# A change to a kernel

A Trainium2 kernel in Tile for eight cores. Each change is traced through the code before it is run; then its result is given, and at the end why.

## The inputs

From the reference program:

~~~python
kernel_name = 'mk_perceiver_d1_seqx_r2_0ef1a9'
~~~

The reference program's inputs, by name, type and shape, before any split over the cores:

~~~text
x: bfloat16 [1, 512, 512]
ctx_1024: bfloat16 [1, 8192, 512]
L0_xattn_Wq: bfloat16 [512, 512]
L0_xattn_bq: bfloat16 [512]
L0_xattn_Wk: bfloat16 [512, 512]
L0_xattn_bk: bfloat16 [512]
L0_xattn_Wv: bfloat16 [512, 512]
L0_xattn_bv: bfloat16 [512]
L0_xattn_We: bfloat16 [512, 512]
L0_xattn_be: bfloat16 [512]
L0_attn_W_qkva: bfloat16 [1536, 512]
L0_attn_gamma: bfloat16 [512]
L0_ffn_gate_w: bfloat16 [16, 512]
L0_ffn_w1: bfloat16 [16, 512, 512]
L0_ffn_w2: bfloat16 [16, 512, 512]
L0_ffn_shared_gu: bfloat16 [1024, 512]
L0_ffn_shared_down: bfloat16 [512, 512]
~~~

## The kernel

This version passes the check below. Parts that the changes do not touch are left out, as marked.

~~~python
import concourse.bass as bass
import concourse.tile as tile
from concourse import mybir
BF = mybir.dt.bfloat16
F32 = mybir.dt.float32
I32 = mybir.dt.int32
ACT = mybir.ActivationFunctionType
ALU = mybir.AluOpType
AX = mybir.AxisListType
GROUPS = [list(range(8))]
SCALE = 1.0 / (32.0 ** 0.5)
LN_EPS = 1e-5
BIG = 1e26
MAGIC = float(0x5F3759DF)
TINY = LN_EPS * 1e-24 / 512.0
def input_shard_spec():
    every = ("core_a", "core_b", "hbm")
    return {
        "ctx_1024": (None, every, None),
        "L0_ffn_w1": (every, None, None),
        "L0_ffn_w2": (every, None, None),
    }
def kernel(tc, ins, outs):
# ... lines 24 to 26 left out
    with tc.sbuf_pool(name="sb", bufs=1) as sb, \
            tc.psum_pool(name="ps", bufs=1, reuse_waits="tile") as psp, \
# ... lines 29 to 31 left out
        def T(shape, dt, name):
            key = (name, *shape)
            if key not in kept:
                kept[key] = sb.tile(shape, dt, name=name)
            return kept[key]
        names = [0]
        def bank(b, shape=(128, 512)):
            names[0] += 1
            return psp.tile(list(shape), F32, name=f"b{names[0]}", offset=b * 2048)
        ring = [7]
        turn = [0]
        def ps_tile():
            turn[0] += 1
            return bank(ring[turn[0] % len(ring)])
# ... lines 46 to 57 left out
        dnT = T([128, 4, 512], BF, "dnT")
        gwT = T([128, 4, 16], BF, "gwT")
        def wslice(key, lo, hi):
            return ins[key][:, lo:hi].rearrange("(k p) e -> p k e", p=128)
        def xload(c):
            nc.sync.dma_start(out=xt[c][:], in_=x[c * 256:(c + 1) * 256, :].rearrange("(q p) d -> p q d", p=128))
# ... lines 64 to 82 left out
        identb = T([128, 128], BF, "identb")
# ... lines 84 to 90 left out
        bq, be, gam = (bcol[:, 4 * i:4 * i + 4] for i in range(3))
# ... lines 92 to 103 left out
        sel = sel2[:, 0, 0:16]
        own = T([128, 16], BF, "own")
        nc.gpsimd.tensor_copy(own[:], identb[:, bass.ds(pid * 16, 16)])
        def make_sel():
            self32 = T([128, 16], F32, "self32")
            nc.vector.tensor_reduce(out=self32[:], in_=identb[:].rearrange("p (r a) -> p a r", a=16), axis=AX.X, op=ALU.add)
            nc.vector.tensor_copy(sel, self32[:])
            nc.vector.tensor_copy(sel2[:, 1, 16:32], self32[:])
        epsb = T([128, 1], F32, "epsb")
        nc.vector.memset(epsb[:], LN_EPS)
        def warm(n, t):
            for i in range(n):
                nc.tensor.matmul(t[:, 0:128], lhsT=ones[:], rhs=ones[:], start=True, stop=True)
        def bc(ap, n=4):
            return ap.unsqueeze(1).to_broadcast([128, n, ap.shape[-1]])
# ... lines 119 to 131 left out
        def biases(t):
            nc.tensor.matmul(t[:, 0:16], lhsT=braw[:], rhs=identb[0:16, 0:16], start=True, stop=True)
            nc.vector.tensor_copy(bcol[:], t[:, 0:16])
            nc.vector.tensor_copy(bvh[:], bcol[:, 12:16])
# ... lines 136 to 139 left out
        def x_stats(c, q):
            st = T([128, 2, 6], F32, f"bn{c}")
            nc.vector.bn_stats(out=st[:, q, :], in_=xt[c][:, q, :])
            nc.vector.bn_aggr(out=mv[c][:, q, :], in_=st[:, q, :])
        def x_rstd(c):
            nc.scalar.activation(rstd[c][:], mv[c][:, :, 1], ACT.Ln, bias=epsb[:])
            nc.scalar.activation(rstd[c][:], rstd[c][:], ACT.Exp, scale=-0.5)
        def x_norm(c):
            for q in range(2):
                nc.vector.tensor_scalar(out=xn0[c][:, q, :], in0=xt[c][:, q, :], scalar1=mv[c][:, q, 0:1],
                                        scalar2=rstd[c][:, q:q + 1], op0=ALU.subtract, op1=ALU.mult)
        def x_turn(c, half, t, eng="dve"):
            for i in range(2):
                m = 2 * half + i
                for q in range(2):
                    nc.tensor.matmul(t[:, i * 256 + q * 128:i * 256 + (q + 1) * 128], lhsT=xn0[c][:, q, m * 128:(m + 1) * 128],
                                     rhs=identb[:], start=(i == 0 and q == 0), stop=(i == 1 and q == 1))
            dst = xc[c][:, 2 * half:2 * half + 2, :].rearrange("p m t -> p (m t)")
            if eng == "act":
                nc.scalar.activation(dst, t, ACT.Identity)
            else:
                nc.vector.tensor_copy(dst, t)
        def q_proj(pairs, t):
            for i, (c, g) in enumerate(pairs):
                for k in range(4):
                    nc.tensor.matmul(t[:, i * 256:(i + 1) * 256], lhsT=wq[:, k, g * 128:(g + 1) * 128], rhs=xc[c][:, k, :],
                                     start=(i == 0 and k == 0), stop=(i == len(pairs) - 1 and k == 3))
            (c, g), n = pairs[0], len(pairs)
            nc.vector.tensor_scalar(out=qT[:, g, c:c + n, :].rearrange("p c t -> p (c t)"), in0=t[:, 0:n * 256],
                                    scalar1=bq[:, g:g + 1], scalar2=None, op0=ALU.add)
        def k_proj(g, h, t, eng="dve"):
            for k in range(4):
                nc.tensor.matmul(t, lhsT=wk[:, k, g * 128:(g + 1) * 128], rhs=ctxT[h][:, k, :], start=(k == 0), stop=(k == 3))
            dst = kT[:, g, h * 512:(h + 1) * 512]
            if eng == "act":
                nc.scalar.activation(dst, t, ACT.Identity)
            else:
                nc.vector.tensor_copy(dst, t)
        def v_proj(g, h, t):
            for i in range(4):
                for k in range(4):
                    nc.tensor.matmul(t[:, i * 128:(i + 1) * 128], lhsT=ctxT[h][:, k, i * 128:(i + 1) * 128],
                                     rhs=wv[:, k, g * 128:(g + 1) * 128], start=(i == 0 and k == 0), stop=(i == 3 and k == 3))
            nc.vector.tensor_copy(vaug[:, 4 * h:4 * h + 4, 4 * g:4 * g + 4, 0:32],
                                  t.rearrange("p (i h e) -> p i h e", i=4, h=4))
# ... lines 185 to 187 left out
        rw = [T([128, 2, 16], F32, f"rw_{c}") for c in range(2)]
        r4 = [[T([128, 512], BF, f"r4_{c}_{q}") for q in range(2)] for c in range(2)]
        r5 = [[T([128, 512], BF, f"r5_{c}_{q}") for q in range(2)] for c in range(2)]
        every = [t for c in range(2) for t in (*r1[c], r2[c], r3[c], rw[c], *r4[c], *r5[c])]
        def scores(i, c, g, ktp, safe=False):
            ts = [bank(2 * ((2 * i + pr) % 3), (128, 2, 2, 256)) for pr in range(2)]
            for kt in range(2):
                for pr in range(2):
                    for hh in range(2):
                        j = 2 * pr + hh
                        ko = (2 * ktp + kt) * 128
                        nc.tensor.matmul(ts[pr][:, hh, kt, :], lhsT=kT[32 * j:32 * j + 32, g, ko:ko + 128],
                                         rhs=qT[32 * j:32 * j + 32, g, c, :], start=not safe or kt == 0, stop=not safe)
            if safe:
                for j in range(4):
                    for kt in range(2):
                        nc.tensor.matmul(ts[j // 2][:, j % 2, kt, :], lhsT=pick[32 * j:32 * j + 32, 4 * g + j, :],
                                         rhs=mT[c][32 * j:32 * j + 32, :],
                                         start=False, stop=kt == 1)
            ps = []
            for pr in range(2):
                p = pp.tile([128, 2, 2, 256], BF, name="P")
                nc.scalar.activation(p[:], ts[pr][:], ACT.Exp, scale=SCALE)
                ps.append(p)
            return ps
        def av(g, ktp, pr, p, acc):
            for kt in range(2):
                for hh in range(2):
                    j = 2 * pr + hh
                    for qc in range(2):
                        first = ktp == 0 and pr == 0 and kt == 0 and hh == 0 and qc == 0
                        last = ktp == 3 and pr == 1 and kt == 1 and hh == 1 and qc == 1
                        nc.tensor.matmul(acc[:, qc, j, :], lhsT=p[:, hh, kt, qc * 128:(qc + 1) * 128],
                                         rhs=vaug[:, 2 * ktp + kt, 4 * g + j, :], start=first, stop=last)
        def finish_group(c, g, acc, cc, sems):
            ob = T([128, 2, 2, 128], BF, f"ob{c}_{g}")
            nc.vector.tensor_copy(ob[:, :, 0, :].rearrange("p q (h e) -> p q h e", e=32), acc[:, :, :, 0:32])
            dst = ob[:, :, 1, :].rearrange("p q (h e) -> p q h e", e=32)
            if g == 3:
                nc.vector.tensor_copy(dst, acc[:, :, :, 32:33].to_broadcast([128, 2, 4, 32]))
            else:
                sb4 = T([128, 2, 4, 1], BF, f"sb4_{c}_{g}")
                nc.vector.tensor_copy(sb4[:], acc[:, :, :, 32:33])
                nc.gpsimd.tensor_copy(dst, sb4[:].to_broadcast([128, 2, 4, 32]))
            inc = cc.remote_dma_broadcast_einops(
                r1[c][g][:].rearrange("p q v e -> p (q v e)"), ob[:].rearrange("p q v e -> p (q v e)"),
                remote_sem=sems[g], rearrange="R (S a) f -> S (R a) f")
            cc.wait_inc(sems[g], inc, acquire=[r1[c][g][:]])
        an = [T([128, 4, 32], BF, f"an{c}") for c in range(2)]
        u = [T([128, 4, 32], F32, f"u{c}") for c in range(2)]
        def merge(c, gs):
            n = len(gs)
            po = ps_tile()
            for i, g in enumerate(gs):
                r = r1[c][g]
                for v in range(2):
                    for q in range(2):
                        o = (v * n + i) * 32 + 16 * q
                        nc.tensor.matmul(po[:, o:o + 16], lhsT=r[:, q, v, :], rhs=sel,
                                         start=(i == 0 and q == 0 and v == 0), stop=(i == n - 1 and q == 1 and v == 1))
            w = n * 32
            rs = T([128, w], F32, f"rS{c}_{gs[0]}")
            sl = slice(gs[0], gs[-1] + 1)
            nc.vector.reciprocal(rs[:], po[:, w:2 * w])
            nc.vector.tensor_tensor(out=an[c][:, sl, :].rearrange("p g t -> p (g t)"), in0=po[:, 0:w], in1=rs[:], op=ALU.mult)
            nc.vector.tensor_tensor(out=u[c][:, sl, :].rearrange("p g t -> p (g t)"), in0=po[:, w:2 * w], in1=rs[:], op=ALU.max)
        xb = [T([128, 4, 2, 16], F32, f"xb{c}") for c in range(2)]
        xbc = [T([128, 4, 32], F32, f"xbc{c}") for c in range(2)]
        xbh = T([128, 4, 2, 32], BF, "xbh")
        wem = T([128, 4, 128], BF, "wem")
        def own_x(t):
            for m in range(4):
                for k in range(4):
                    nc.tensor.matmul(t[:, 256 + m:257 + m], lhsT=we[:, k, m * 128:(m + 1) * 128], rhs=bvh[:, k:k + 1],
                                     start=(m == 0 and k == 0), stop=False)
            for c in range(2):
                for m in range(4):
                    for q in range(2):
                        o = ((c * 4 + m) * 2 + q) * 16
                        nc.tensor.matmul(t[:, o:o + 16], lhsT=xt[c][:, q, m * 128:(m + 1) * 128], rhs=own[:],
                                         start=False, stop=(o == 240))
            nc.vector.tensor_tensor(out=be2[:], in0=t[:, 256:260], in1=be, op=ALU.add)
            for c in range(2):
                nc.vector.tensor_tensor(out=xb[c][:].rearrange("p m q a -> p m (q a)"),
                                        in0=t[:, c * 128:(c + 1) * 128].rearrange("p (m s) -> p m s", m=4),
                                        in1=be2[:].unsqueeze(2).to_broadcast([128, 4, 32]), op=ALU.add)
                nc.vector.tensor_copy(xbh[:, :, c, :], xb[c][:].rearrange("p m q a -> p m (q a)"))
        def centre_x(t):
            for m in range(4):
                nc.tensor.matmul(t[:, 0:64], lhsT=ones[:], rhs=xbh[:, m].rearrange("p c t -> p (c t)"), start=(m == 0), stop=(m == 3))
            for c in range(2):
                nc.vector.tensor_tensor(out=xbc[c][:], in0=xb[c][:].rearrange("p m q a -> p m (q a)"),
                                        in1=bc(t[:, c * 32:(c + 1) * 32]), op=ALU.subtract)
        def we_mean(g):
            s = T([128, 1], F32, f"wes{g}")
            nc.vector.tensor_reduce(out=s[:], in_=we[:, g, :], axis=AX.X, op=ALU.add)
            nc.vector.tensor_scalar(out=wem[:, g, :], in0=s[:].to_broadcast([128, 128]), scalar1=-1.0 / 512.0, scalar2=None,
                                    op0=ALU.mult)
        eps2 = {}
        for tag, val in (("a", TINY * 2.0 ** 42), ("f", LN_EPS)):
            eps2[tag] = T([128, 1], F32, "eps2" + tag)
            nc.vector.memset(eps2[tag][:], val)
        ln21 = T([128, 1], F32, "ln21")
        nc.vector.memset(ln21[:], 21.0 * 0.6931471805599453)
        def out_proj(c, gs, xp, first, last):
            for g in gs:
                for m in range(4):
                    wm = we[:, g, m * 128:(m + 1) * 128]
                    a = an[c][:, g, :]
                    nc.tensor.matmul(xp[:, m * 32:(m + 1) * 32], lhsT=wm, rhs=a, start=(first and g == gs[0] and m == 0), stop=False)
                    nc.tensor.matmul(xp[:, m * 32:(m + 1) * 32], lhsT=wem[:, g, :], rhs=a, start=False, stop=(last and m == 3 and g == gs[-1]))
        def out_plain(c, xq):
            for g in range(4):
                for m in range(4):
                    nc.tensor.matmul(xq[:, m * 32:(m + 1) * 32], lhsT=we[:, g, m * 128:(m + 1) * 128], rhs=an[c][:, g, :],
                                     start=(g == 0 and m == 0), stop=(g == 3 and m == 3))
        X = [{}, {}]
        def v3(ap):
            return ap.rearrange("p (m t) -> p m t", m=4)
        def inv_std(c, tag, st):
            rs = T([128, 32], F32, f"rs{tag}{c}")
            if c == 0 and tag == "a":
                v = T([128, 32], F32, f"v{tag}{c}")
                nc.vector.tensor_scalar(out=v[:], in0=st[:, 0:32], scalar1=0.0 if tag == "a" else LN_EPS, scalar2=TINY,
                                        op0=ALU.add, op1=ALU.max)
                rsqrt(rs[:], v[:], 32, f"{tag}{c}")
            else:
                up = 2.0 ** 42 if tag == "a" else 1.0
                nc.scalar.activation(rs[:], st[:, 0:32], ACT.Ln, scale=up, bias=eps2[tag][:])
                nc.scalar.activation(rs[:], rs[:], ACT.Exp, scale=-0.5, bias=ln21[:] if tag == "a" else 0.0)
            return rs
        def square_mean(c, tag, d):
            sq = T([128, 4, 32], BF, f"sq{tag}{c}")
            nc.vector.tensor_tensor(out=sq[:], in0=d[:], in1=d[:], op=ALU.mult)
            X[c]["sq" + tag] = sq
        def mean_mm(src):
            st = ps_tile()
            for m in range(4):
                nc.tensor.matmul(st[:, 0:32], lhsT=ones[:], rhs=src[:, m], start=(m == 0), stop=(m == 3))
            return st
        def s1_first(c, gs):
            X[c]["xp"] = ps_tile()
            out_proj(c, gs, X[c]["xp"], True, gs[-1] == 3)
        def s1_last(c):
            d = X[c]["d"] = T([128, 4, 32], F32, f"d{c}")
            nc.vector.tensor_tensor(out=d[:], in0=v3(X[c]["xp"][:, 0:128]), in1=xbc[c][:], op=ALU.add)
            square_mean(c, "a", d)
        def s2(c):
            d = X[c]["d"]
            st = mean_mm(X[c]["sqa"])
            rs = inv_std(c, "a", st)
            xn = X[c]["xn"] = T([128, 4, 32], BF, f"xn{c}")
            nc.vector.scalar_tensor_tensor(out=xn[:], in0=bc(rs[:]), scalar=TINY ** -0.5, in1=d[:], op0=ALU.min, op1=ALU.mult)
        def s2_x1(c):
            x1 = X[c]["x1"] = T([128, 4, 32], F32, f"x1_{c}")
            xq = ps_tile()
            out_plain(c, xq)
            nc.vector.tensor_tensor(out=x1[:], in0=v3(xq[:, 0:128]), in1=xb[c][:].rearrange("p m q a -> p m (q a)"), op=ALU.add)
        def s3(c, cc, sems):
            for _ in s3_parts(c, cc, sems):
                pass
        def s3_parts(c, cc, sems):
            xn = X[c]["xn"]
            if len(ring) > 2:
                ha, hv, hq = (ps_tile()[:, 0:128] for _ in range(3))
            else:
                hp = ps_tile()
                ha, hv, hq = (hp[:, i * 128:(i + 1) * 128] for i in range(3))
            for j, (h, e0) in enumerate(((ha, 8), (hv, 4), (hq, 0))):
                if j == 2 and c == 0:
                    yield
                for i in range(4):
                    for k in range(4):
                        lone = len(ring) > 2
                        nc.tensor.matmul(h[:, i * 32:(i + 1) * 32], lhsT=wqg[:, k, (e0 + i) * 128:(e0 + i + 1) * 128], rhs=xn[:, k, :],
                                         start=(i == 0 and k == 0 and (lone or j == 0)),
                                         stop=(i == 3 and k == 3 and (lone or j == 2)))
            tz = T([128, 4, 2, 16], F32, f"tz{c}")
            a, a0 = az[c], a0z[c]
# ... lines 367 to 369 left out
            tv = tz[:].rearrange("p m q t -> p (m q) t")
            nc.vector.tensor_scalar(out=a[:, :, 1:16], in0=tv[:, :, 1:16], scalar1=0.5, scalar2=0.5, op0=ALU.mult, op1=ALU.add)
            nc.vector.tensor_scalar(out=a0[:, :, 0:1], in0=tv[:, :, 0:1], scalar1=0.5, scalar2=0.5, op0=ALU.mult, op1=ALU.add)
            a2 = a[:].rearrange("p s t -> p (s t)")
            nc.vector.tensor_tensor_scan(out=yl, data0=a2, data1=hv,
                                         initial=0.0, op0=ALU.mult, op1=ALU.add)
            nc.vector.tensor_tensor_scan(out=pl, data0=a2, data1=a0[:].rearrange("p s t -> p (s t)"),
                                         initial=0.0, op0=ALU.mult, op1=ALU.add)
            cy = T([128, 16], F32, f"cy{c}")
            nc.vector.tensor_copy(cy[:], ypl[:].rearrange("p v (s t) -> p (v s) t", t=16)[:, :, 15])
            inc = cc.remote_dma_broadcast_einops(r2[c][:], cy[:], remote_sem=sems[4], repeat="R p f -> S p R f")
            cc.wait_inc(sems[4], inc, acquire=[r2[c][:]])
            X[c]["gate"] = pl, yl, hq
            if c == 0:
                s3_tail(c)
        def s3_tail(c):
            pl, yl, hq = X[c]["gate"]
            x1 = X[c]["x1"]
            nc.vector.tensor_tensor(out=yl, in0=yl, in1=hq, op=ALU.mult)
            nc.vector.tensor_tensor(out=pl, in0=pl, in1=hq, op=ALU.mult)
            nc.vector.tensor_tensor(out=yl, in0=yl, in1=x1[:].rearrange("p m t -> p (m t)"), op=ALU.add)
            X[c]["pl"], X[c]["yl"] = pl, yl
            if c == 1:
                nc.vector.tensor_copy(yaz[1][:, :, 0], carry[0][:, :, 16])
        def s4(c):
            pa, ya = paz[c], yaz[c]
            rr = r2[c][:].rearrange("p r (v m q) -> p v m q r", v=2, m=4, q=2)
            nc.vector.tensor_copy(pa[:, :, 1:17].rearrange("p m (q r) -> p m q r", q=2), rr[:, 0])
            nc.vector.tensor_copy(ya[:, :, 1:17].rearrange("p m (q r) -> p m q r", q=2), rr[:, 1])
            nc.vector.tensor_tensor_scan(out=carry[c][:].rearrange("p m s -> p (m s)"),
                                         data0=pa[:].rearrange("p m s -> p (m s)"),
                                         data1=ya[:].rearrange("p m s -> p (m s)"),
                                         initial=0.0, op0=ALU.mult, op1=ALU.add)
            x2 = X[c]["x2"] = T([128, 4, 32], F32, f"x2_{c}")
            mine = carry[c][:, :, 0:16].rearrange("p m (q r) -> p m q r", q=2)[:, :, :, bass.ds(pid, 1)]
            nc.vector.tensor_tensor(out=x2[:].rearrange("p m (q t) -> p m q t", q=2),
                                    in0=X[c]["pl"].rearrange("p (m q t) -> p m q t", m=4, q=2),
                                    in1=mine.to_broadcast([128, 4, 2, 16]), op=ALU.mult)
            yl = v3(X[c]["yl"])
            x2h = X[c]["x2h"] = T([128, 4, 32], BF, f"x2h{c}")
            nc.vector.tensor_tensor(out=x2h[:], in0=x2[:], in1=yl, op=ALU.add)
            nc.vector.tensor_tensor(out=x2[:], in0=x2[:], in1=yl, op=ALU.add)
        def s5(c, between=lambda: None):
            x2 = X[c]["x2"]
            mt = mean_mm(X[c]["x2h"])
            between()
            d3 = X[c]["d3"] = T([128, 4, 32], F32, f"d{c}")
            nc.vector.tensor_tensor(out=d3[:], in0=x2[:], in1=bc(mt[:, 0:32]), op=ALU.subtract)
            square_mean(c, "f", d3)
            x2l = X[c]["x2l"] = T([128, 4, 32], BF, f"x2l{c}")
            nc.gpsimd.tensor_tensor(out=x2l[:], in0=x2[:], in1=X[c]["x2h"][:], op=ALU.subtract)
        def s6(c, cc, sems, between=lambda: None):
            d3 = X[c]["d3"]
            st = mean_mm(X[c]["sqf"])
            between()
            rs = inv_std(c, "f", st)
            xf = X[c]["xf"] = T([128, 4, 32], F32, f"xf{c}")
            xh = X[c]["xh"] = T([128, 4, 32], BF, f"xh{c}")
            nc.vector.tensor_tensor(out=xh[:], in0=d3[:], in1=bc(rs[:]), op=ALU.mult)
            inc = cc.remote_dma_broadcast_einops(r3[c][:].rearrange("p r m t -> p r (m t)"), xh[:].rearrange("p m t -> p (m t)"),
                                                 remote_sem=sems[5], repeat="R p f -> S p R f")
            cc.wait_inc(sems[5], inc, acquire=[r3[c][:]])
            nc.vector.tensor_tensor(out=xf[:], in0=d3[:], in1=bc(rs[:]), op=ALU.mult)
        def s7_router(c):
            xf = X[c]["xf"]
            lg = ps_tile()
            for k in range(4):
                nc.tensor.matmul(lg[0:32, 0:16], lhsT=xf[:, k, :], rhs=gwf[:, k, :], start=(k == 0), stop=(k == 3))
            t8 = T([32, 8], F32, f"t8{c}")
            lgs = T([32, 16], F32, f"lgs{c}")
            nc.vector.tensor_copy(lgs[:], lg[0:32, 0:16])
            nc.vector.max(out=t8[:], in_=lgs[:])
            nm = T([32, 1], F32, f"nm{c}")
            nc.vector.tensor_scalar(out=nm[:], in0=t8[:, 0:1], scalar1=-1.0, scalar2=None, op0=ALU.mult)
            ex = T([32, 16], F32, f"ex{c}")
            X[c]["router"] = lgs, t8, nm, ex
        def s7_exp(c):
            lgs, t8, nm, ex = X[c]["router"]
            nc.scalar.activation(ex[:], lgs[:], ACT.Exp, bias=nm[:])
        def s7_weights(c, cc, sems):
            lgs, t8, nm, ex = X[c]["router"]
            wt = T([32, 16], F32, f"wt{c}")
            ws = T([32, 1], F32, f"ws{c}")
            nc.vector.scalar_tensor_tensor(out=wt[:], in0=lgs[:], scalar=t8[:, 3:4], in1=ex[:], op0=ALU.is_ge, op1=ALU.mult)
            nc.vector.tensor_reduce(out=ws[:], in_=wt[:], axis=AX.X, op=ALU.add)
            nc.vector.reciprocal(ws[:], ws[:])
            nc.vector.tensor_scalar(out=wt[:], in0=wt[:], scalar1=ws[:, 0:1], scalar2=None, op0=ALU.mult)
            inc = cc.remote_dma_broadcast_einops(rw[c][:], wt[:], remote_sem=sems[6], repeat="R (q a) f -> S (R a) q f",
                                                 sizes={"a": 16})
            cc.wait_inc(sems[6], inc, acquire=[rw[c][:]])
        def s7_shared(c):
            xh = X[c]["xh"]
            gp = ps_tile()
            for i in range(8):
                for k in range(4):
                    nc.tensor.matmul(gp[:, i * 32:(i + 1) * 32], lhsT=guT[:, k, i * 128:(i + 1) * 128], rhs=xh[:, k, :],
                                     start=(i == 0 and k == 0), stop=(i == 7 and k == 3))
            X[c]["gp"] = gp
        def s7_sh(c):
            gp = X[c]["gp"]
            sg = T([128, 128], F32, f"sg{c}")
            sh = X[c]["sh"] = T([128, 4, 32], BF, f"sh{c}")
            nc.scalar.activation(sg[:], gp[:, 0:128], ACT.Silu)
            nc.vector.tensor_tensor(out=sh[:].rearrange("p m t -> p (m t)"), in0=sg[:], in1=gp[:, 128:256], op=ALU.mult)
        def s8(c, n, t=None):
            e, i2 = divmod(n, 2)
            if n == 0:
                X[c]["hid"] = T([128, 2, 4, 256], BF, f"hid{c}")
            h = ps_tile() if t is None else t
            for i in range(2):
                for k in range(4):
                    io = (2 * i2 + i) * 128
                    nc.tensor.matmul(h[:, i * 256:(i + 1) * 256], lhsT=w1T[e][:, k, io:io + 128],
                                     rhs=r3[c][:, :, k, :].rearrange("p r (q a) -> p q r a", a=16),
                                     start=(i == 0 and k == 0), stop=(i == 1 and k == 3))
            X[c]["h", n] = h
        def s8_hid(c, n):
            e, i2 = divmod(n, 2)
            nc.scalar.activation(X[c]["hid"][:, e, 2 * i2:2 * i2 + 2].rearrange("p i t -> p (i t)"), X[c]["h", n][:], ACT.Silu)
        def s9_w(c):
            wmy = X[c]["wmy"] = T([128, 2, 2], F32, f"wmy{c}")
            nc.vector.tensor_copy(wmy[:], rw[c][:, :, bass.ds(pid * 2, 2)])
        def s9(c, q, e):
            hid = X[c]["hid"]
            o = X[c]["o", q, e] = ps_tile()
            for i in range(4):
                nc.tensor.matmul(o[:], lhsT=hid[:, e, i, 128 * q:128 * q + 128], rhs=w2T[e][:, i, :],
                                 start=(i == 0), stop=(i == 3))
        def s9_scale(c, q):
            o0 = X[c]["o0", q] = pp.tile([128, 512], F32, name="s")
            nc.scalar.activation(o0[:], X[c]["o", q, 0][:], ACT.Identity, scale=X[c]["wmy"][:, q, 0:1])
        def s9_send(c, q, cc, sems):
            pt = T([128, 512], BF, f"pt{c}_{q}")
            nc.vector.scalar_tensor_tensor(out=pt[:], in0=X[c]["o", q, 1][:], scalar=X[c]["wmy"][:, q, 1:2],
                                           in1=X[c]["o0", q][:], op0=ALU.mult, op1=ALU.add)
            inc = cc.remote_dma_broadcast_einops(r4[c][q][:], pt[:], remote_sem=sems[7 + q], rearrange="R (S a) f -> S (R a) f")
            cc.wait_inc(sems[7 + q], inc, acquire=[r4[c][q][:]])
        def s10x(c):
            fp = X[c]["fp"] = bank(6 + c)
            for m in range(4):
                for part in ("x2h", "x2l"):
                    nc.tensor.matmul(fp[0:32, m * 128:(m + 1) * 128], lhsT=X[c][part][:, m, :], rhs=identb[:],
                                     start=(m == 0 and part == "x2h"), stop=False)
        def s10d(c, ks=range(4)):
            fp = X[c]["fp"]
            for i in ks:
                nc.tensor.matmul(fp[0:32, :], lhsT=X[c]["sh"][:, i, :], rhs=dnT[:, i, :], start=False, stop=(i == 3))
            if 3 in ks:
                res = X[c]["res"] = T([32, 512], F32, f"res{c}")
                nc.scalar.activation(res[:], fp[0:32, :], ACT.Identity)
        def s11(c, q, cc, sems):
            fp = ps_tile()
            fo = T([32, 512], BF, f"fo{c}_{q}")
            nc.tensor.matmul(fp[0:32, :], lhsT=sel2[:, q, :], rhs=r4[c][q][:], start=True, stop=True)
            nc.vector.tensor_tensor(out=fo[:], in0=fp[0:32, :], in1=X[c]["res"][:], op=ALU.add)
            inc = cc.remote_dma_broadcast_einops(r5[c][q][:], fo[16 * q:16 * q + 16, :], remote_sem=sems[9 + q], repeat="R a f -> S (R a) f")
            cc.wait_inc(sems[9 + q], inc, acquire=[r5[c][q][:]])
            nc.sync.dma_start(out=out[0, c * 256 + q * 128:c * 256 + (q + 1) * 128, :], in_=r5[c][q][:])
        okb = [T([128, 128], BF, f"ok{c}") for c in range(2)]
        cnt = T([128, 1], F32, "cnt")
        rc = T([128, 8], F32, "rc")
        flag = T([128, 1], I32, "flag")
        def guard(c):
            nc.gpsimd.tensor_scalar(out=okb[c][:], in0=u[c][:].rearrange("p g t -> p (g t)"), scalar1=BIG, scalar2=None,
                                    op0=ALU.is_le)
        def guard_send(cc, sem):
            t = ps_tile()
            for c in range(2):
                nc.tensor.matmul(t[:, 0:128], lhsT=ones[:], rhs=okb[c][:], start=c == 0, stop=c == 1)
            junk = T([128, 128], F32, "junk")
            nc.scalar.activation(junk[:], t[:, 0:128], ACT.Identity, accum_out=cnt[:])
            inc = cc.remote_dma_broadcast_einops(rc[:].unsqueeze(2), cnt[:], remote_sem=sem, repeat="R p f -> S p R f")
            cc.wait_inc(sem, inc, acquire=[rc[:]])
        def guard_read():
            n = 8
            while n > 1:
                n //= 2
                nc.gpsimd.tensor_tensor(out=rc[:, 0:n], in0=rc[:, 0:n], in1=rc[:, n:2 * n], op=ALU.add)
            nc.gpsimd.tensor_scalar(out=flag[:], in0=rc[:, 0:1], scalar1=511.9, scalar2=None, op0=ALU.is_lt)
        def row_max(cc, sem):
            mx = T([128, 4, 16], F32, "mx")
# ... lines 551 to 553 left out
            for cq in range(4):
                c, qc = divmod(cq, 2)
                for hd in range(16):
                    g, j = divmod(hd, 4)
                    for h in range(2):
                        t = ps_tile()
                        nc.tensor.matmul(t[:], lhsT=qT[32 * j:32 * j + 32, g, c, qc * 128:(qc + 1) * 128],
                                         rhs=kT[32 * j:32 * j + 32, g, h * 512:(h + 1) * 512], start=True, stop=True)
                        nc.vector.tensor_reduce(out=m2[:, h:h + 1], in_=t[:], axis=AX.X, op=ALU.max)
                    nc.vector.tensor_tensor(out=mx[:, cq, hd:hd + 1], in0=m2[:, 0:1], in1=m2[:, 1:2], op=ALU.max)
            inc = cc.remote_dma_broadcast_einops(rm[:], mx[:].rearrange("p c h -> p (c h)"), remote_sem=sem,
                                                 repeat="R p f -> S p R f")
            cc.wait_inc(sem, inc, acquire=[rm[:]])
            nc.vector.tensor_reduce(out=gm[:], in_=rm[:].rearrange("p r f -> p f r"), axis=AX.X, op=ALU.max)
            g3 = gm[:].rearrange("p (c h) -> p c h", c=4)
# ... lines 569 to 591 left out
        steps = [(c, g, ktp) for c, g in order for ktp in range(4)]
        wt_ = bank(6)
        x_stats(0, 0)
        x_stats(0, 1)
# ... lines 596 to 598 left out
        x_stats(1, 1)
        warm(55, wt_)
        x_turn(0, 0, bank(0)[:])
        x_turn(0, 1, bank(1)[:], eng="act")
        x_rstd(1)
        biases(bank(2))
        k_proj(0, 0, bank(4)[:], eng="act")
        x_norm(1)
        q_proj([(0, 0)], bank(3))
        x_turn(1, 0, bank(5)[:])
        x_turn(1, 1, bank(4)[:])
        for k in range(4):
            nc.gpsimd.tensor_scalar(out=wqg[:, k, :], in0=wqg[:, k, :], scalar1=gam[:, k:k + 1], scalar2=None, op0=ALU.mult)
        nc.gpsimd.tensor_copy(gwf[:], gwT[:])
        with tc.collective(replica_groups=GROUPS, shared_outs=[t[:] for t in (rc, *every)], sems=23) as cc:
            sems = [cc.sems[0:11], cc.sems[11:22]]
            P = {}
            acc = {}
            def do_av(i, pr):
                c, g, ktp = steps[i]
                if (c, g) not in acc:
                    acc[c, g] = bank(6, (128, 2, 4, 33))
                av(g, ktp, pr, P[i][pr], acc[c, g])
                if ktp == 3 and pr == 1:
                    finish_group(c, g, acc[c, g], cc, sems[c])
            s0, s1 = sems
            gates = s3_parts(0, cc, s0)
            plan = [
                (50, lambda: merge(0, [0, 1, 2])),
                (53, lambda: merge(0, [3])),
                (54, lambda: (s1_first(0, [0, 1, 2, 3]), s1_last(0))),
                (55.5, lambda: s2(0)),
                (56, lambda: s2_x1(0)),
                (58, lambda: next(gates)),
                (59, lambda: next(gates, None)),
                (63, lambda: merge(1, [0, 1, 2])),
            ]
            dve = {18: make_sel, 19: lambda: we_mean(0), 20: lambda: we_mean(1), 21: lambda: we_mean(2), 22: lambda: we_mean(3)}
            n = len(steps)
            ring[:] = [6]
            def place(h):
                while plan and plan[0][0] <= h:
                    plan.pop(0)[1]()
            for i in range(n + 1):
                if i < n:
                    c, g, ktp = steps[i]
                    P[i] = scores(i, c, g, ktp)
                    place(2 * i - 0.5)
                if i >= 1:
                    do_av(i - 1, 0)
                turned = i >= 1 and steps[i - 1][2] == 3
                if turned:
                    do_av(i - 1, 1)
                if i == 3:
                    nc.scalar.preload_act_table_set("exp_and_others")
                if i in beside:
                    fn, *args = beside[i]
                    fn(*args, ps_tile()[:])
                else:
                    place(2 * i)
                if i == 0:
                    ring[:] = [7]
                if i >= 1 and not turned:
                    do_av(i - 1, 1)
                place(2 * i + 1)
                if i in dve:
                    dve[i]()
            assert not plan
            LN, SILU = "natural_log_exp_and_others", "silu_and_others"
            ring[:] = [0, 1, 2, 3, 4, 5]
            turn[0] = -1
            nc.scalar.preload_act_table_set(LN)
            s1_first(1, [0, 1, 2])
            s4(0)
            idle = bank(7)
            warm(12, idle)
            s5(0)
            warm(8, idle)
            s6(0, cc, s0, lambda: (merge(1, [3]), warm(10, idle)))
            out_proj(1, [3], X[1]["xp"], False, True)
            s1_last(1)
            s7_router(0)
            s7_shared(0)
            s7_exp(0)
            guard(0)
            s2(1)
            s7_weights(0, cc, s0)
            nc.scalar.preload_act_table_set(SILU)
            s10x(0)
            s3(1, cc, s1)
            s7_sh(0)
            s8(0, 0)
            s8_hid(0, 0)
            s2_x1(1)
            s8(0, 1)
            s8_hid(0, 1)
            s8(0, 2)
            s8_hid(0, 2)
            nc.scalar.preload_act_table_set(LN)
            guard(1)
            s3_tail(1)
            s9_w(0)
            s8(0, 3, bank(7))
            s4(1)
            s5(1, lambda: s9(0, 0, 0))
            s6(1, cc, s1, lambda: s9(0, 1, 0))
            s9_scale(0, 0)
            s9_scale(0, 1)
            s7_router(1)
            s10d(0)
            s7_shared(1)
            s7_exp(1)
            nc.scalar.preload_act_table_set(SILU)
            s8_hid(0, 3)
            s7_sh(1)
            s7_weights(1, cc, s1)
            guard_send(cc, cc.sems[22])
            s10x(1)
            s8(1, 0)
            s8_hid(1, 0)
            s9(0, 0, 1)
            s9_send(0, 0, cc, s0)
            s9(0, 1, 1)
            s9_send(0, 1, cc, s0)
            guard_read()
            s8(1, 1)
            s8_hid(1, 1)
            s11(0, 0, cc, s0)
            s8(1, 2)
            s8_hid(1, 2)
            s8(1, 3)
            s8_hid(1, 3)
            s9_w(1)
            s9(1, 0, 0)
            s9_scale(1, 0)
            s11(0, 1, cc, s0)
            s9(1, 1, 0)
            s9_scale(1, 1)
            s9(1, 0, 1)
            s9_send(1, 0, cc, s1)
            s10d(1)
            s9(1, 1, 1)
            s9_send(1, 1, cc, s1)
            s11(1, 0, cc, s1)
            s11(1, 1, cc, s1)
        redo = nc.values_load(flag[0:1, 0:1], min_val=0, max_val=1, skip_runtime_bounds_check_because="a comparison's result")
        with tc.If(redo > 0):
            with tc.collective(replica_groups=GROUPS, shared_outs=[t[:] for t in (rm, *every)], sems=23) as cc:
                sems = [cc.sems[0:11], cc.sems[11:22]]
                ring[:] = [7]
                row_max(cc, cc.sems[22])
                for c in range(2):
                    sm = sems[c]
                    X[c] = {}
                    for g in range(4):
                        ac = bank(6, (128, 2, 4, 33))
                        for ktp in range(4):
                            ps = scores(ktp, c, g, ktp, safe=True)
                            for pr in range(2):
                                av(g, ktp, pr, ps[pr], ac)
                        finish_group(c, g, ac, cc, sm)
                    ring[:] = [0, 1, 2, 3, 4, 5]
                    merge(c, [0, 1, 2, 3])
                    s1_first(c, [0, 1, 2, 3])
                    s1_last(c)
                    s2(c)
                    s2_x1(c)
                    s3(c, cc, sm)
                    if c == 1:
                        s3_tail(c)
                    s4(c)
                    s5(c)
                    s6(c, cc, sm)
                    s7_shared(c)
                    s7_sh(c)
                    s7_router(c)
                    s7_exp(c)
                    s7_weights(c, cc, sm)
                    s9_w(c)
                    for n in range(4):
                        s8(c, n)
                        s8_hid(c, n)
                    for q in range(2):
                        for e in range(2):
                            s9(c, q, e)
                        s9_scale(c, q)
                        s9_send(c, q, cc, sm)
                    s10x(c)
                    s10d(c)
                    for q in range(2):
                        s11(c, q, cc, sm)
                    ring[:] = [7]
~~~

## The check

Each version is built for the chip and then run in the instruction-level simulator with its race detector on. The run must end, and the outputs must be finite and agree with the reference within bounds. A version can fail by a data race, a semaphore race, a deadlock, NaN or inf, wrong values, a read of memory that it has not written, or a refusal by the build. The simulator fills memory that was never written with NaN and refuses most reads of bytes that still belong to an earlier tile. Tile gives a tile its slot at its first write; tiles of one tag take their slots in the order in which the code first writes them, while other ready work may be reordered; a deadlock over slots is found when the kernel is built. The race detector takes semaphore waits and drains, with what follows from them, as order. Queue order serves between TensorE's matmuls and transposes, except in the row-tile case below; on another engine it does not order a compute instruction's write after an earlier compute instruction's read, whatever the distance. It also counts as data races, when nothing orders them, two engines on one PSUM bank and 32-partition quadrant, reads included; two matmuls from different row tiles of one tiling mode into one bank and quadrant; and two Pool instructions in which different Q7 cores both read or both write the same 16 partitions, the cores being counted from each operand's start partition. A wait on an engine's compute instruction covers its earlier compute instructions. Most reads of SBUF or PSUM bytes last written under another tensor's name are refused, padding included.

## Change 1, to the kernel above

~~~diff
--- before.py
+++ after.py
@@ -223,7 +223,9 @@
             ob = T([128, 2, 2, 128], BF, f"ob{c}_{g}")
             nc.vector.tensor_copy(ob[:, :, 0, :].rearrange("p q (h e) -> p q h e", e=32), acc[:, :, :, 0:32])
             dst = ob[:, :, 1, :].rearrange("p q (h e) -> p q h e", e=32)
-            if g == 3:
+            if g == 3 and c == 1:
+                nc.scalar.activation(dst, acc[:, :, :, 32:33].to_broadcast([128, 2, 4, 32]), ACT.Identity)
+            elif g == 3:
                 nc.vector.tensor_copy(dst, acc[:, :, :, 32:33].to_broadcast([128, 2, 4, 32]))
             else:
                 sb4 = T([128, 2, 4, 1], BF, f"sb4_{c}_{g}")
@@ -235,7 +237,8 @@
             cc.wait_inc(sems[g], inc, acquire=[r1[c][g][:]])
         an = [T([128, 4, 32], BF, f"an{c}") for c in range(2)]
         u = [T([128, 4, 32], F32, f"u{c}") for c in range(2)]
-        def merge(c, gs):
+        X = [{}, {}]
+        def merge(c, gs, split=False):
             n = len(gs)
             po = ps_tile()
             for i, g in enumerate(gs):
@@ -248,6 +251,11 @@
             w = n * 32
             rs = T([128, w], F32, f"rS{c}_{gs[0]}")
             sl = slice(gs[0], gs[-1] + 1)
+            X[c]["po", gs[0]] = po, rs, w, sl
+            if not split:
+                merge_rows(c, gs[0])
+        def merge_rows(c, g0):
+            po, rs, w, sl = X[c]["po", g0]
             nc.vector.reciprocal(rs[:], po[:, w:2 * w])
             nc.vector.tensor_tensor(out=an[c][:, sl, :].rearrange("p g t -> p (g t)"), in0=po[:, 0:w], in1=rs[:], op=ALU.mult)
             nc.vector.tensor_tensor(out=u[c][:, sl, :].rearrange("p g t -> p (g t)"), in0=po[:, w:2 * w], in1=rs[:], op=ALU.max)
@@ -301,7 +309,6 @@
                 for m in range(4):
                     nc.tensor.matmul(xq[:, m * 32:(m + 1) * 32], lhsT=we[:, g, m * 128:(m + 1) * 128], rhs=an[c][:, g, :],
                                      start=(g == 0 and m == 0), stop=(g == 3 and m == 3))
-        X = [{}, {}]
         def v3(ap):
             return ap.rearrange("p (m t) -> p m t", m=4)
         def inv_std(c, tag, st):
@@ -325,8 +332,8 @@
             for m in range(4):
                 nc.tensor.matmul(st[:, 0:32], lhsT=ones[:], rhs=src[:, m], start=(m == 0), stop=(m == 3))
             return st
-        def s1_first(c, gs):
-            X[c]["xp"] = ps_tile()
+        def s1_first(c, gs, t=None):
+            X[c]["xp"] = ps_tile() if t is None else t
             out_proj(c, gs, X[c]["xp"], True, gs[-1] == 3)
         def s1_last(c):
             d = X[c]["d"] = T([128, 4, 32], F32, f"d{c}")
@@ -416,8 +423,6 @@
             d3 = X[c]["d3"] = T([128, 4, 32], F32, f"d{c}")
             nc.vector.tensor_tensor(out=d3[:], in0=x2[:], in1=bc(mt[:, 0:32]), op=ALU.subtract)
             square_mean(c, "f", d3)
-            x2l = X[c]["x2l"] = T([128, 4, 32], BF, f"x2l{c}")
-            nc.gpsimd.tensor_tensor(out=x2l[:], in0=x2[:], in1=X[c]["x2h"][:], op=ALU.subtract)
         def s6(c, cc, sems, between=lambda: None):
             d3 = X[c]["d3"]
             st = mean_mm(X[c]["sqf"])
@@ -504,25 +509,47 @@
                                            in1=X[c]["o0", q][:], op0=ALU.mult, op1=ALU.add)
             inc = cc.remote_dma_broadcast_einops(r4[c][q][:], pt[:], remote_sem=sems[7 + q], rearrange="R (S a) f -> S (R a) f")
             cc.wait_inc(sems[7 + q], inc, acquire=[r4[c][q][:]])
-        def s10x(c):
-            fp = X[c]["fp"] = bank(6 + c)
+        def s10(c):
+            dp = ps_tile()
             for m in range(4):
-                for part in ("x2h", "x2l"):
-                    nc.tensor.matmul(fp[0:32, m * 128:(m + 1) * 128], lhsT=X[c][part][:, m, :], rhs=identb[:],
-                                     start=(m == 0 and part == "x2h"), stop=False)
-        def s10d(c, ks=range(4)):
-            fp = X[c]["fp"]
-            for i in ks:
-                nc.tensor.matmul(fp[0:32, :], lhsT=X[c]["sh"][:, i, :], rhs=dnT[:, i, :], start=False, stop=(i == 3))
-            if 3 in ks:
-                res = X[c]["res"] = T([32, 512], F32, f"res{c}")
-                nc.scalar.activation(res[:], fp[0:32, :], ACT.Identity)
+                for i in range(4):
+                    nc.tensor.matmul(dp[:, m * 32:(m + 1) * 32], lhsT=dnT[:, i, m * 128:(m + 1) * 128], rhs=X[c]["sh"][:, i, :],
+                                     start=(m == 0 and i == 0), stop=(m == 3 and i == 3))
+            x3 = X[c]["x2"]
+            nc.vector.tensor_tensor(out=x3[:], in0=x3[:], in1=v3(dp[:, 0:128]), op=ALU.add)
+            hi = X[c]["hi"] = T([128, 4, 32], BF, f"hi{c}")
+            lo = X[c]["lo"] = T([128, 4, 32], BF, f"lo{c}")
+            nc.gpsimd.tensor_copy(hi[:], x3[:])
+            nc.gpsimd.tensor_tensor(out=lo[:], in0=x3[:], in1=hi[:], op=ALU.subtract)
+        def s10_turn(c, t, toks, last):
+            n = len(toks)
+            for m in range(4):
+                for part in ("hi", "lo"):
+                    nc.tensor.matmul(t[0:n, m * 128:(m + 1) * 128], lhsT=X[c][part][:, m, toks[0]:toks[0] + n], rhs=identb[:],
+                                     start=(m == 0 and part == "hi"), stop=last and m == 3 and part == "lo")
+        def s10_res(c):
+            t = ps_tile()
+            s10_turn(c, t, range(32), True)
+            res = X[c]["res"] = T([32, 512], F32, f"res{c}")
+            nc.scalar.activation(res[:], t[0:32, :], ACT.Identity)
+        def s11_ready(c, q):
+            t = X[c]["fp", q] = ps_tile()
+            s10_turn(c, t, range(16 * q, 16 * q + 16), False)
+        def s11_sum(c, q, cc, sems):
+            t = X[c]["fp", q]
+            fo = T([16, 512], BF, f"fs{c}_{q}")
+            nc.tensor.matmul(t[0:16, :], lhsT=sel, rhs=r4[c][q][:], start=False, stop=True)
+            nc.vector.tensor_copy(fo[:, 0:256], t[0:16, 0:256])
+            nc.scalar.activation(fo[:, 256:512], t[0:16, 256:512], ACT.Identity)
+            s11_out(c, q, fo[:], cc, sems)
         def s11(c, q, cc, sems):
             fp = ps_tile()
             fo = T([32, 512], BF, f"fo{c}_{q}")
             nc.tensor.matmul(fp[0:32, :], lhsT=sel2[:, q, :], rhs=r4[c][q][:], start=True, stop=True)
             nc.vector.tensor_tensor(out=fo[:], in0=fp[0:32, :], in1=X[c]["res"][:], op=ALU.add)
-            inc = cc.remote_dma_broadcast_einops(r5[c][q][:], fo[16 * q:16 * q + 16, :], remote_sem=sems[9 + q], repeat="R a f -> S (R a) f")
+            s11_out(c, q, fo[16 * q:16 * q + 16, :], cc, sems)
+        def s11_out(c, q, fo, cc, sems):
+            inc = cc.remote_dma_broadcast_einops(r5[c][q][:], fo, remote_sem=sems[9 + q], repeat="R a f -> S (R a) f")
             cc.wait_inc(sems[9 + q], inc, acquire=[r5[c][q][:]])
             nc.sync.dma_start(out=out[0, c * 256 + q * 128:c * 256 + (q + 1) * 128, :], in_=r5[c][q][:])
         okb = [T([128, 128], BF, f"ok{c}") for c in range(2)]
@@ -631,7 +658,8 @@
                 (56, lambda: s2_x1(0)),
                 (58, lambda: next(gates)),
                 (59, lambda: next(gates, None)),
-                (63, lambda: merge(1, [0, 1, 2])),
+                (63, lambda: merge(1, [0, 1, 2], split=True)),
+                (64, lambda: s4(0)),
             ]
             dve = {18: make_sel, 19: lambda: we_mean(0), 20: lambda: we_mean(1), 21: lambda: we_mean(2), 22: lambda: we_mean(3)}
             n = len(steps)
@@ -667,45 +695,45 @@
             LN, SILU = "natural_log_exp_and_others", "silu_and_others"
             ring[:] = [0, 1, 2, 3, 4, 5]
             turn[0] = -1
+            idle = bank(5)
+            ring[:] = [0, 1, 2, 3, 4]
             nc.scalar.preload_act_table_set(LN)
-            s1_first(1, [0, 1, 2])
-            s4(0)
-            idle = bank(7)
-            warm(12, idle)
             s5(0)
+            merge_rows(1, 0)
             warm(8, idle)
-            s6(0, cc, s0, lambda: (merge(1, [3]), warm(10, idle)))
+            s6(0, cc, s0, lambda: s1_first(1, [0, 1, 2], bank(6)))
+            s7_router(0)
+            merge(1, [3])
+            s7_exp(0)
+            s7_shared(0)
             out_proj(1, [3], X[1]["xp"], False, True)
+            ring[:] = [0, 1, 2, 3, 4, 5]
             s1_last(1)
-            s7_router(0)
-            s7_shared(0)
-            s7_exp(0)
+            s7_weights(0, cc, s0)
             guard(0)
             s2(1)
-            s7_weights(0, cc, s0)
             nc.scalar.preload_act_table_set(SILU)
-            s10x(0)
+            s8(0, 0)
             s3(1, cc, s1)
             s7_sh(0)
-            s8(0, 0)
             s8_hid(0, 0)
-            s2_x1(1)
             s8(0, 1)
             s8_hid(0, 1)
+            s2_x1(1)
             s8(0, 2)
             s8_hid(0, 2)
             nc.scalar.preload_act_table_set(LN)
             guard(1)
             s3_tail(1)
             s9_w(0)
-            s8(0, 3, bank(7))
+            s9(0, 0, 0)
             s4(1)
-            s5(1, lambda: s9(0, 0, 0))
+            s5(1, lambda: s8(0, 3, bank(7)))
             s6(1, cc, s1, lambda: s9(0, 1, 0))
             s9_scale(0, 0)
             s9_scale(0, 1)
+            s10(0)
             s7_router(1)
-            s10d(0)
             s7_shared(1)
             s7_exp(1)
             nc.scalar.preload_act_table_set(SILU)
@@ -713,7 +741,7 @@
             s7_sh(1)
             s7_weights(1, cc, s1)
             guard_send(cc, cc.sems[22])
-            s10x(1)
+            s10_res(0)
             s8(1, 0)
             s8_hid(1, 0)
             s9(0, 0, 1)
@@ -736,11 +764,13 @@
             s9_scale(1, 1)
             s9(1, 0, 1)
             s9_send(1, 0, cc, s1)
-            s10d(1)
+            s10(1)
             s9(1, 1, 1)
             s9_send(1, 1, cc, s1)
-            s11(1, 0, cc, s1)
-            s11(1, 1, cc, s1)
+            s11_ready(1, 0)
+            s11_ready(1, 1)
+            s11_sum(1, 0, cc, s1)
+            s11_sum(1, 1, cc, s1)
         redo = nc.values_load(flag[0:1, 0:1], min_val=0, max_val=1, skip_runtime_bounds_check_because="a comparison's result")
         with tc.If(redo > 0):
             with tc.collective(replica_groups=GROUPS, shared_outs=[t[:] for t in (rm, *every)], sems=23) as cc:
@@ -783,8 +813,8 @@
                             s9(c, q, e)
                         s9_scale(c, q)
                         s9_send(c, q, cc, sm)
-                    s10x(c)
-                    s10d(c)
+                    s10(c)
+                    s10_res(c)
                     for q in range(2):
                         s11(c, q, cc, sm)
                     ring[:] = [7]
~~~

### Trace

1. Hunks, in order.
   - `finish_group`: for `g == 3 and c == 1`, the denominator half of `ob` is copied by ScalarE instead of VectorE, reading `acc` (bank 6).
   - `X` moves above `merge`. `merge` gains `split`, and its VectorE part becomes `merge_rows`, keyed `X[c]["po", gs[0]]`.
   - `s1_first` may take a tile.
   - `s5` loses `x2l`.
   - `s10x` and `s10d` become `s10` (tile `dp`, in-place add to `x2`, new `hi`/`lo`), `s10_turn`, `s10_res`, `s11_ready`, `s11_sum` (new `fs`) and `s11_out`.
   - The plan gets the split merge at 63 and `s4(0)` at 64.
   - The tail is reordered: `idle` goes to bank 5, `xp` of c=1 to bank 6, and the ring has five banks, then six.
   - The If branch calls `s10` and `s10_res`.

2. ScalarE copy in `finish_group`. The input is `acc[:, :, :, 32:33].to_broadcast([128, 2, 4, 32])`, a PSUM read with three free dims, and the output is bf16 in SBUF. The Trainium skill (PSUM) gives ScalarE reads of any dtype, and SBUF output is free of the 4-byte PSUM write rule. Identity is among the fillers present in every activation table set, so the set active at i=32 does not matter. The other half of `ob` is still the VectorE copy. The send reads both halves after both writes.

3. Do VectorE and ScalarE collide on bank 6 here? Both read the one tile `acc`, with no data dependency between them. The Trainium skill (PSUM) makes a read against a read on one bank and quadrant an error. However, Tile's bank-level tracking serialises any same-bank pair of two engines within one tensor. Both accesses name one tile, so a wait falls between them.

4. Split merge. At i=31, `place(63)` runs `merge(1, [0, 1, 2], split=True)`, with ring [7], so `po` is in bank 7. Its `rs` is [128,96], and 2w = 192 columns fit. `merge_rows(1, 0)` comes after `s5(0)`. Is bank 7 given away in between? i=32 runs `do_av(31,0)` and `do_av(31,1)`, then `s4(0)`, which has no PSUM tile. Whether `beside` holds 32 is not printed, though `place(65)` would run `s4(0)` anyway and `assert not plan` covers it. After the loop come `bank(5)` and `s5(0)`, which draws bank 0. Bank 7 is next taken by `s8(0, 3, bank(7))`, well after `merge_rows`. The key ("po", 0) is set before use, and `merge(1, [3])` uses ("po", 3).

5. `s4(0)` at 64. It needs `X[0]["pl"]` and `X[0]["yl"]`, set by `s3_tail(0)`, which the second `next(gates, None)` runs at 59. `r2[0]` is sent and acquired in the same generator. Each core sends it before reading it, in the same program order, so no cross-core cycle arises. `carry[0]` is written before `s3_tail(1)` reads it.

6. Tail banks, counting `turn` from -1.
   - `s5(0)` bank 0; `s6(0)` mean bank 1; `xp` of c=1 bank 6; `s7_router(0)` bank 2; `merge(1,[3])` bank 3; `s7_shared(0)` bank 4, held as `gp`.
   - The ring becomes six with turn=4: `s2(1)` takes bank 5 (from `idle`, which nobody reads).
   - `s8(0,0)` bank 0; `s3(1)` banks 1, 2, 3, with hq in 3.
   - `s7_sh(0)` reads bank 4, then `s8(0,1)` takes bank 4. `s2_x1(1)` bank 5; `s8(0,2)` bank 0.
   - `s3_tail(1)` reads hq in bank 3; `s9(0,0,0)` bank 1; `s5(1)` mean bank 2; `s8(0,3)` bank 7; `s6(1)` mean bank 3, after hq's read; `s9(0,1,0)` bank 4.

   Does any new tile precede an old tile's last reader? ha (bank 1) and hv (bank 2) are used by the gate and scan in `s3(1)`. Part of that gate is left out, but `hv` ends at the printed scan, and `tz`, formed from the gate, is read within `s3(1)`. No overtaken tile so far.

7. The tail continued. `s9_scale` reads banks 1 and 4. `s10(0)` dp bank 5, `s7_router(1)` bank 0, `s7_shared(1)` bank 1, `guard_send` bank 2, `s10_res(0)` bank 3, `s8(1,0)` bank 4, `s9(0,0,1)` bank 5, `s9(0,1,1)` bank 0, `s8(1,1)` bank 1, `s11(0,0)` bank 2, `s8(1,2)` bank 3, `s8(1,3)` bank 4, `s9(1,0,0)` bank 5, `s11(0,1)` bank 0, `s9(1,1,0)` bank 1, `s9(1,0,1)` bank 2, `s10(1)` bank 3, `s9(1,1,1)` bank 4, `s11_ready(1,0)` bank 5, `s11_ready(1,1)` bank 0. Every earlier occupant's reader stands above its successor: `s9(1,0,0)` in bank 5 is read by `s9_scale(1,0)`, and `s11(0,1)` in bank 0 by its own add. No slot cycle appears. `s9(0,0,0)` needs only `hid` for e=0, from n=0 and 1, both issued.

8. `xp` in bank 6. `s1_first(1, [0, 1, 2], bank(6))` runs inside `s6(0)`, after `finish_group(1,3)` read `acc`. Its `an[1][:, 0:3]` comes from `merge_rows(1, 0)`, already issued. `out_proj(1, [3], ..., False, True)` follows `merge(1,[3])`, with no `start` in between in bank 6. `s1_last(1)` comes after both.

9. `s10` shapes. `lhsT=dnT[:, i, m*128:...]` is [128,128] and `rhs=sh[:, i, :]` is [128,32]; the sum over i gives d-rows by tokens, matching `x2` as [128,4,32]. One `start` clears the bank, and later m columns find clear bits and overwrite. The in-place add has one PSUM input, as VectorE allows. Who else reads `x2` later? Only `s5`, earlier; Tile tracks the write after it. `hi` and `lo` are GpSimd operations on SBUF only, on partitions 0 to 127, with `lo` reading `hi` through a tracked dependency. The deleted `x2l` has no surviving reader, since `s10x` is gone as well.

10. Values. hi+lo turned through `identb` rebuilds x2 plus the shared part, which earlier was x2h + x2l + sh·dn. For `s11_ready(1,1)`, tokens 16 to 31 are `hi[:, m, 16:32]`, landing in rows 0 to 15. Then `sel` (16 columns) adds the `r4` sum with start=False. All 512 columns of quadrant 0 have their bits set by the hi matmuls, so the sum accumulates. `s11`'s `sel2[:, 1, 16:32]` holds the same matrix shifted, so rows agree with `fo[16:32]`.

11. `s11_sum` reads `t[0:16, 0:256]` on VectorE and `t[0:16, 256:512]` on ScalarE: one bank, one quadrant, independent outputs. Could they overlap? As in step 3 both belong to one tile, so Tile orders the pair; the columns being disjoint would not have saved it. `fs` is fully written, 256 + 256 columns, before `s11_out` sends [16,512] to `r5`.

12. If branch. `X[c] = {}` is filled again by merge, `s10` and `s10_res` before `s11` reads `res`. `sh` and `x2` are set by `s7_sh` and `s4`. Growth in SBUF is hi/lo 1 KiB, `fs` 2 KiB, less 512 bytes of `x2l`: small. Table sets: `s7_exp(0)` and `s2(1)` remain under LN, and the Silu calls follow the SILU preload.

13. Weighing: bank turnover, values, operands and remote ordering all close. The riskiest new access is the paired VectorE and ScalarE read of `t` in `s11_sum`, with the like pair on `acc`; it is closed because both name a single tile, whose same-bank accesses Tile serialises. The forecast is that the version passes, with a bank conflict as the remaining risk.

Verdict before the run: it passes the check (chance of passing: 82 in 100).

### Result

The version passed the check.

## Why change 1 passed

A near version deadlocked:

~~~text
concourse.bass_interp.DeadlockException: Deadlock detected!
Tile b116_1992 (needed by I-1993, InstMatmult from kernel.py::333) is waiting for a slot of tag 'offset=0 bytes=2048 bufs=1 align_bytes=32' of pool 'ps' (bufs=1); all of that tag's slots are held by b115_1938.
If the tiles on a line above must be live at the same time, raise bufs= for their tag or give some of them another tag.
If tiles on the same bytes must be live at the same time, give one of them other bytes, for example with offset= or a larger ring window.
Core 0, ins I-1994, InstMatmult from kernel.py::333 deadlocked waiting for instruction I-1993, InstMatmult from kernel.py::333 to start in instruction I-1994
[cut]
~~~

From that version to this one:

~~~diff
--- before.py
+++ after.py
@@ -333,6 +333,6 @@
                 nc.tensor.matmul(st[:, 0:32], lhsT=ones[:], rhs=src[:, m], start=(m == 0), stop=(m == 3))
             return st
-        def s1_first(c, gs):
-            X[c]["xp"] = ps_tile()
+        def s1_first(c, gs, t=None):
+            X[c]["xp"] = ps_tile() if t is None else t
             out_proj(c, gs, X[c]["xp"], True, gs[-1] == 3)
         def s1_last(c):
@@ -702,5 +702,5 @@
             merge_rows(1, 0)
             warm(8, idle)
-            s6(0, cc, s0, lambda: s1_first(1, [0, 1, 2]))
+            s6(0, cc, s0, lambda: s1_first(1, [0, 1, 2], bank(6)))
             s7_router(0)
             merge(1, [3])
~~~

The easiest place to break is the PSUM ring in the tail, where one unread tile can be overtaken by a tile that its own reader waits behind. `gp` from `s7_shared(0)` is read only by `s7_sh(0)`, written after `s2(1)` and `s3(1)`.

With `s1_first(1, [0, 1, 2], bank(6))` that call draws no ring turn. On the five-bank ring, `s5(0)`, the `s6(0)` mean, `s7_router(0)`, `merge(1, [3])` and `s7_shared(0)` take banks 0 to 4. The ring grows to six and `s2(1)` takes bank 5, left by `idle`.

The near version spent a turn on `xp`. `s7_shared(0)` then fell at turn 5 on bank 0 (5 mod 5), and `s2(1)` at turn 6 on bank 0 (6 mod 6). The message fits: b116, needed by a matmul at the printed `mean_mm` line, waits for `offset=0`, held by b115. The message names no function, but these are `s2(1)`'s `st` and `gp`: the numbers b115 and b116 are consecutive, so the two tiles were drawn one after the other, and a `mean_mm` tile follows directly on another tile in bank 0 only where the ring grows from five banks to six.

The rule comes from the message and the check: one slot per bank, and tiles of one tag are first written in code order. `gp` is freed only by `s7_sh(0)`, whose place in the code is after `s2(1)`, and the message shows that its reads were not moved ahead: b115 still held the slot. Tile found it while building, so nothing reached a chip.

The trace in hindsight. The forecast was right. Step 6 decided it: it counted `gp` into bank 4 and `s2(1)` into bank 5, and the recount agrees, as does step 7's walk to `s11_ready(1,1)` in bank 0. Step 13 named the paired reads of `t` as riskiest, while the near version's break was in the ring that step 6 had closed. Step 4 rested on the left-out `beside`, steps 4 and 8 on the left-out `order`, and step 6 partly on the left-out gate lines. The pass settles those doubts for the simulator, and the same-tile reads of steps 3 and 11 too.

To carry over. When a change adds or removes a draw from a PSUM ring, or changes the ring's length in mid-sequence, recount every bank from there on and check that no tile lands on one whose last reader is written later.
